# A transformer block with attention, block-quantised feed-forward layers and product-key experts

A Trainium2 kernel in raw Bass, and a series of changes to it. Each change is traced through the code, then its result is given.

The kernel runs one program per engine and orders the programs with named semaphores. Its central loop makes 64 passes, four chunks of feed-forward weights times 16 candidate shrinks. In each pass the vector engine (even g) or the scalar engine (odd g) rounds into qy, the vector engine clips into qr, and the tensor engine subtracts the weight magnitudes in PSUM. The scalar engine then squares into qd, gpsimd folds into qf, and the vector engine sums into err. Attention and feed-forward work is interleaved in this loop, the buffers from qy to err have two slots each, and e_up is loaded into EU, which lies on the memory released by QP, once reduced reaches 64.

## The inputs

The reference program's inputs, by name, type and shape:

~~~text
x: float32 [4, 256, 256]
ctx_1024: float32 [4, 256, 128]
fside_BxS2xS2_0: float32 [4, 256, 256]
L0_xattn_Wq: float32 [128, 128]
L0_xattn_bq: float32 [128]
L0_xattn_Wk: float32 [128, 128]
L0_xattn_bk: float32 [128]
L0_ffn_w_fc: float32 [1024, 256]
L0_ffn_w_proj: float32 [256, 1024]
L1_ffn_Wq: float32 [256, 512]
L1_ffn_keys: float32 [4, 128, 2, 64]
L1_ffn_e_down: float32 [2048, 256]
L1_ffn_e_up: float32 [2048, 256]
~~~

## The kernel

This version passes the check below. Parts that the changes do not touch are left out, as marked.

~~~python
from contextlib import ExitStack
import concourse.bass as bass
import numpy as np
from concourse import mybir
ALU = mybir.AluOpType
ACT = mybir.ActivationFunctionType
F32 = mybir.dt.float32
F32R = mybir.dt.float32r
BF16 = mybir.dt.bfloat16
U32 = mybir.dt.uint32
AX = mybir.AxisListType
P = 128
MAGIC = 12582912.0
LN_EPS = 1e-5
SQ_EPS = 1e-6
SQ_MAX = 127.0
TB_BLOCK = 64
TB_MAX = 15.0
TB_FLOOR = 1e-8
SHRINKS = [float(np.float32(s)) for s in np.linspace(0.4, 1.0, 16)]
SHRINK_STEP = 0.04
STEPS = [round(s / SHRINK_STEP) for s in SHRINKS]
MAGIC_BF = 192.0
NOT_BEST = 9.0
def build(nc, x, ctx_1024, fside, wq0, bq0, wk0, bk0, w_fc, w_proj, wq1, keys, e_down, e_up, out):
    B, S, D = x.shape
    C = ctx_1024.shape[2]
    HID = w_fc.shape[0]
    H, NK, _, DK = keys.shape
    E = e_down.shape[0]
    K = 8
    NT = B * S // P
    TPB = S // P
    EROWS = E // NK
    NS = len(SHRINKS)
    CH = 1024
    NBLK = CH // TB_BLOCK
    NCH = 2 * HID * D // P // CH
    NU = NCH * NS
    ctx = ExitStack()
    with ctx:
        def sb(name, shape, dt=F32):
            return ctx.enter_context(nc.sbuf_tensor(name, shape, dt))
        def sem(name):
            return ctx.enter_context(nc.semaphore(name))
        X = sb("X", [P, NT, D])
        CTX = sb("CTX", [P, NT, C])
        GUW = sb("GUW", [P, NT, D])
        ctxT = sb("ctxT", [P, B * S])
        XN = sb("XN", [P, NT, D])
        with nc.sbuf_tensor("QP", [P, 2, 2, CH], F32R) as QP:
            pass
        EU = sb("EU", [P, EROWS, D])
        EDT = sb("EDT", [P, 2, E])
        keysT = sb("keysT", [P, H, NK])
        WQ1 = sb("WQ1", [P, 2, H * 2 * DK])
        ident = sb("ident", [P, P])
        identb = sb("identb", [P, P], BF16)
        nidentr = sb("nidentr", [P, P], F32R)
        ones = sb("ones", [P, P])
        magic_bf = sb("magic_bf", [P, 1])
        nmagic = sb("nmagic", [P, 1])
        lneps = sb("lneps", [P, 1])
        stab = sb("stab", [P, 1, NS])
        slot16 = sb("slot16", [P, 1])
        iota8 = sb("iota8", [P, 1, K])
        stats = sb("stats", [P, NT, 6])
        mv = sb("mv", [P, NT, 2])
        rstd = sb("rstd", [P, NT])
        s_slack = sb("s_slack", [P, 1])
        bq = sb("bq", [P, 1])
        bk = sb("bk", [P, 1])
        ARENA = 33 * 1024
        arena = sb("arena", [P, ARENA])
        def cut(at, n, dt=F32):
            v = arena[:, at:at + n]
            return v if dt == F32 else v.bitcast(dt)
        KI = 1024
        W = cut(0, 4 * KI)
        W1T = cut(4 * KI, 2 * KI).rearrange("p (k o) -> p k o", k=2)
        W2T = cut(6 * KI, 2 * KI).rearrange("p (k o) -> p k o", k=HID // P)
        h2T = cut(8 * KI, 8 * KI).rearrange("p (k t) -> p k t", k=HID // P)
        xnT = cut(16 * KI, 2 * KI).rearrange("p (k t) -> p k t", k=2)
        qu = cut(18 * KI, 2 * CH).rearrange("p (s n) -> p s n", s=2)
        qy = cut(20 * KI, CH, BF16).rearrange("p (s n) -> p s n", s=2)
        qr = cut(21 * KI, CH, BF16).rearrange("p (s n) -> p s n", s=2)
        qd = cut(22 * KI, 2 * CH).rearrange("p (s n) -> p s n", s=2)
        qf = cut(28 * KI, CH).rearrange("p (s b n) -> p s b n", s=2, b=NBLK)
        stepI = cut(31 * KI, CH, BF16).rearrange("p (j c) -> p j c", j=NS)
        qt = cut(32 * KI, CH)
        ED = cut(24 * KI, 4 * KI).rearrange("p (e d) -> p e d", e=EROWS)
        KY = cut(28 * KI, 512).rearrange("p (h c) -> p h c", h=H)
        W0 = cut(28 * KI + 512, 512).rearrange("p (w c) -> p w c", w=4)
        hr = cut(29 * KI, 1024).rearrange("p (s n) -> p s n", s=2)
        err = cut(30 * KI, 2 * NBLK * NS).rearrange("p (s b j) -> p s b j", s=2, b=NBLK)
        errm = cut(30 * KI + 512, NBLK * NS).rearrange("p (b j) -> p b j", b=NBLK)
        qs = cut(30 * KI + 768, 10 * NBLK).rearrange("p (s b) -> p s b", s=10)
        qkT = cut(8 * KI, 2 * KI).rearrange("p (w t) -> p w t", w=2)
        att = cut(10 * KI, 2 * KI).rearrange("p (n m) -> p n m", n=NT)
        attT = cut(12 * KI, 2 * KI).rearrange("p (n m) -> p n m", n=NT)
        xs = cut(0, 2 * KI).rearrange("p (n d) -> p n d", n=NT)
        ws = cut(2 * KI, 2 * KI).rearrange("p (n d) -> p n d", n=NT)
        xwq = cut(4 * KI, 2 * KI, BF16).rearrange("p (b w n d) -> p b w n d", b=B, w=2, n=2)
# ... lines 104 to 114 left out
        G = cut(0, 8 * KI).rearrange("p (s e t) -> p s e t", s=2, e=EROWS)
        PR = cut(8 * KI, 4 * KI).rearrange("p (s e t) -> p s e t", s=2, e=EROWS)
# ... lines 117 to 152 left out
        coef = sb("coef", [P, H, K])
        cres = sb("cres", [P, H, K])
        pack = sb("pack", [P, 5, H * K], BF16)
        packT = sb("packT", [P, 5, H * K], BF16)
        pair = [ctx.enter_context(nc.psum_tensor(f"pair{i}", [P, 1024], F32)) for i in range(4)]
        bank = [pair[i // 2][:, i % 2 * 512:i % 2 * 512 + 512] for i in range(8)]
        def bk2(i):
            return bank[i][:, :].rearrange("p (a n) -> p a n", a=2)
        ld = {n: sem("ld_" + n) for n in ("x", "ctx", "guw", "w0", "b0", "wfc", "wproj", "wq1", "keys", "ed", "eu")}
        s_const = sem("s_const")
        s_pool = sem("s_pool")
        s_dve = sem("s_dve")
        s_act = sem("s_act")
        names = """w0T_t w0T_e ctxT_t ctxT_e keyT_t keyT_e qk_t qk_e energy_t negmax probs_exp probs xT_t xT_e
            attT_t attT_e attn_t x1 ln1_var ln1_std ln1 guwT_t guwT_e ln2_var ln2_std ln2 x2T_t x2T_e edT_t edT_e
            scaled absolute part1 part2 y_act y_dve clipped diff squared folded reduced wquant wT_t wT_e f1_t f1_e hsq f2_t x2
            ln3_var ln3_std ln3 c_xT_t c_ratio c_root c_diag c_bc_t c_pre c_quant c_qT_t c_qT_e c_h_t c_wsb c_h
            c_silu c_a c_aT_t c_ratio2 c_root2 c_diag2 c_bc2_t c_pre2 c_quant2 c_q2T_t c_q2T_e c_y_t c_wsb2 x3
            ln4_var ln4_std ln4 d_xT_t d_xT_e d_q_t d_q_e d_sim_t d_simread d_g_t d_g_e d_onehot d_c_t d_c_e
            d_up_t d_y stored0 stored1""".split()
        s = {n: sem("s_" + n) for n in names}
        block = ctx.enter_context(nc.Block())
        def on_act(g):
            return 0 < g < NU and g % 2 == 1
        @block.sync
        def _(sp):
            sp.dma_start(CTX[:, :, :], ctx_1024.rearrange("b (n p) c -> p (b n) c", p=P)).then_inc(ld["ctx"], 16)
            sp.dma_start(W0[:, 0, :], wq0).then_inc(ld["w0"], 16)
            sp.dma_start(W0[:, 1, :], wk0).then_inc(ld["w0"], 16)
            sp.dma_start(bq[:, :], bq0.rearrange("(p o) -> p o", o=1)).then_inc(ld["b0"], 16)
            sp.dma_start(bk[:, :], bk0.rearrange("(p o) -> p o", o=1)).then_inc(ld["b0"], 16)
            sp.dma_start(X[:, :, :], x.rearrange("b (n p) d -> p (b n) d", p=P)).then_inc(ld["x"], 16)
            sp.dma_start(W[:, 0:2 * CH].rearrange("p (n d) -> p n d", d=D),
                         w_fc.rearrange("(n p) d -> p n d", p=P)).then_inc(ld["wfc"], 16)
            sp.dma_start(KY, keys.rearrange("h k a d -> k h (a d)")).then_inc(ld["keys"], 16)
            sp.dma_start(GUW[:, :, :], fside.rearrange("b (n p) d -> p (b n) d", p=P)).then_inc(ld["guw"], 16)
            sp.dma_start(W[:, 2 * CH:4 * CH].rearrange("p (n d) -> p n d", d=HID),
                         w_proj.rearrange("(n p) d -> p n d", p=P)).then_inc(ld["wproj"], 16)
            sp.dma_start(ED, e_down.rearrange("(n p) d -> p n d", p=P)).then_inc(ld["ed"], 16)
            sp.dma_start(WQ1[:, :, :], wq1.rearrange("(n p) c -> p n c", p=P)).then_inc(ld["wq1"], 16)
            sp.wait_ge(s["reduced"], NU)
            sp.dma_start(EU[:, :, :], e_up.rearrange("(n p) d -> p n d", p=P)).then_inc(ld["eu"], 16)
            ov = out.rearrange("b (n p) d -> (b n) p d", p=P)
            for t in range(NT):
                sp.wait_ge(s["d_y"], t + 1)
                sp.dma_start(ov[t], yo[:, t % 2, :]).then_inc(s[f"stored{t % 2}"], 16)
            for i in range(2):
                sp.wait_ge(s[f"stored{i}"], 16 * (NT // 2))
        @block.gpsimd
        def _(pool):
            n = [0]
            def link(ins):
                n[0] += 1
                ins.then_inc(s_pool, 1)
                pool.wait_ge(s_pool, n[0])
            link(pool.memset(ident[:, :], 0.0))
            link(pool.affine_select(out=ident[:, :], in_=ident[:, :], compare_op=ALU.not_equal, fill=1.0, base=0,
                                    pattern=[[-1, P]], channel_multiplier=1))
            pool.tensor_copy(identb[:, :], ident[:, :])
            pool.tensor_scalar(nidentr[:, :], ident[:, :], -1.0, None, ALU.mult)
            pool.memset(ones[:, :], 1.0)
            pool.memset(nmagic[:, :], -MAGIC)
            pool.memset(magic_bf[:, :], MAGIC_BF)
            pool.memset(lneps[:, :], LN_EPS)
            for j in range(NS):
                last = pool.memset(stab[:, 0, j:j + 1], SHRINKS[j])
            link(last)
            for q in range(4):
                link(pool.memset(slot16[32 * q:32 * q + 32, :], 16.0 * q))
            link(pool.iota(iota8[:, 0, :], pattern=[[1, K]], base=0, channel_multiplier=0,
                           allow_small_or_imprecise_dtypes=True))
            link(pool.memset(s_slack[:, :], 0.0))
            pool.memset(s_slack[:, :], 0.0).then_inc(s_const, 1)
            def square_hidden(i):
                m, half = i // 2, i % 2
                pool.wait_ge(s["f1_e"], i + 1)
                pool.tensor_tensor(h2T[:, m, half * 512:half * 512 + 512], hr[:, i % 2, :], hr[:, i % 2, :],
                                   ALU.mult).then_inc(s["hsq"], 1)
            def split(c):
                pool.wait_ge(s["part1"], c + 1)
                pool.tensor_tensor(QP[:, c % 2, 1, :], qu[:, c % 2, :], QP[:, c % 2, 0, :].bitcast(F32), ALU.subtract
                                   ).then_inc(s["part2"], 1)
            split(0)
            for g in range(NU):
                pool.wait_ge(s["squared"], g + 1)
                if g >= 2:
                    pool.wait_ge(s["reduced"], g - 1)
                sq = qd[:, g % 2, :].rearrange("p (b n) -> p b n", b=NBLK)
                pool.tensor_tensor(qf[:, g % 2], sq[:, :, 0:32], sq[:, :, 32:64], ALU.add).then_inc(s["folded"], 1)
                if g % NS == 8 and g // NS + 1 < NCH:
                    split(g // NS + 1)
                if 27 <= g < 35:
                    square_hidden(g - 27)
                if 43 <= g < 51:
                    square_hidden(g - 35)
            pool.wait_ge(s["x3"], B)
            pool.iota(iotaJ, pattern=[[1, 64], [0, 32]], base=0, channel_multiplier=0,
                      allow_small_or_imprecise_dtypes=True)
            pool.iota(iotaI, pattern=[[1, P], [0, 32]], base=0, channel_multiplier=0,
                      allow_small_or_imprecise_dtypes=True).then_inc(s_const, 1)
        @block.tensor
        def _(pe):
            def t4(dst, src, idn):
                for k in range(2):
                    for n in range(2):
                        last = pe.transpose(dst[:, k, n * P:n * P + P], src[:, n, k * P:k * P + P], idn)
                return last
            pe.wait_ge(s_const, 1)
            pe.wait_ge(ld["ctx"], 16)
            for i in range(2):
                for n in range(4):
                    last = pe.transpose(bank[1 + i][:, n * P:n * P + P], CTX[:, 4 * i + n, :], ident[:, :])
                last.then_inc(s["ctxT_t"], 1)
            pe.wait_ge(ld["w0"], 32)
            for w in range(2):
                last = pe.transpose(bank[0][:, w * P:w * P + P], W0[:, w, :], ident[:, :])
            last.then_inc(s["w0T_t"], 1)
            pe.wait_ge(ld["keys"], 16)
            for h in range(H):
                last = pe.transpose(bank[3][:, h * P:h * P + P], KY[:, h, :], ident[:, :])
            last.then_inc(s["keyT_t"], 1)
            pe.wait_ge(s["w0T_e"], 1)
            pe.wait_ge(s["ctxT_e"], 2)
            pe.wait_ge(s["keyT_e"], 1)
            for w in range(2):
                for half in range(2):
                    pe.matmul(bank[2 * w + half][:, :], W0[:, 2 + w, :], ctxT[:, half * 512:half * 512 + 512],
                              start=True, stop=True).then_inc(s["qk_t"], 1)
            pe.wait_ge(s["qk_e"], 4)
# ... lines 282 to 287 left out
            def x_transposed(b):
                pe.wait_ge(s["ln1"], b + 1)
                pe.wait_ge(s["probs_exp"], b + 1)
                t4(bk2(b), XN[:, 2 * b:2 * b + 2, :], ident[:, :]).then_inc(s["xT_t"], 1)
            def probs_transposed(b):
                pe.wait_ge(s["probs"], b + 1)
                pe.wait_ge(s["xT_e"], b + 1)
                t4(bk2(b), att[:, 2 * b:2 * b + 2, :], ident[:, :]).then_inc(s["attT_t"], 1)
            def attend(b):
                pe.wait_ge(s["attT_e"], b + 1)
                for n in range(2):
                    for k in range(2):
                        at = b * S + n * P
                        last = pe.matmul(bk2(b)[:, n, :], xnT[:, k, at:at + P], attT[:, 2 * b + k, :],
                                         start=(k == 0), stop=(k == 1))
                last.then_inc(s["attn_t"], 1)
            def gate_weights_transposed(b):
                pe.wait_ge(ld["guw"], 16)
                pe.wait_ge(s["x1"], b + 1)
                t4(bk2(b), GUW[:, 2 * b:2 * b + 2, :], ident[:, :]).then_inc(s["guwT_t"], 1)
            def x1_transposed(b):
                pe.wait_ge(s["guwT_e"], b + 1)
                pe.wait_ge(s["ln2"], b + 1)
                t4(bk2(b), XN[:, 2 * b:2 * b + 2, :], ident[:, :]).then_inc(s["x2T_t"], 1)
            def e_down_transposed(i):
                pe.wait_ge(ld["ed"], 16)
                if i < 4:
                    pe.wait_ge(s["x2T_e"], i + 1)
                else:
                    pe.wait_ge(s["edT_e"], i - 3)
                t4(bk2(i % 4), ED[:, 2 * i:2 * i + 2, :], ident[:, :]).then_inc(s["edT_t"], 1)
            def w_transposed(c):
                pe.wait_ge(s["wquant"], c + 1)
                pe.wait_ge(s["edT_e"], EROWS // 2)
                for i in range(2):
                    if c:
                        pe.wait_ge(s["wT_e"], 2 * c - 1 + i)
                    if c < 2:
                        src = W[:, c * CH + i * 512:c * CH + i * 512 + 512].rearrange("p (n d) -> p n d", n=2)
                        t4(bk2(i), src, ident[:, :]).then_inc(s["wT_t"], 1)
                    else:
                        for k in range(4):
                            at = c * CH + (4 * i + k) * P
                            last = pe.transpose(bank[i][:, k * P:k * P + P], W[:, at:at + P], ident[:, :])
                        last.then_inc(s["wT_t"], 1)
            def ffn1(i):
                m, half = i // 2, i % 2
                pe.wait_ge(s["wT_e"], 2 if i < 8 else 4)
                if i >= 2:
                    pe.wait_ge(s["f1_e"], i - 1)
                for k in range(2):
                    last = pe.matmul(bank[2 + i % 2], W1T[:, k, m * P:m * P + P],
                                     xnT[:, k, half * 512:half * 512 + 512], start=(k == 0), stop=(k == 1))
                last.then_inc(s["f1_t"], 1)
            for g in range(NU):
                c, j = g // NS, g % NS
                pe.wait_ge(s["part2"], c + 1)
                pe.wait_ge(s["clipped"], g + 1)
                if g >= 2:
                    pe.wait_ge(s["squared"], g - 1)
                for half in range(2):
                    cols = slice(half * 512, half * 512 + 512)
                    pe.matmul(bank[4 + 2 * (g % 2) + half], stepI[:, j, :], qr[:, g % 2, cols], start=True, stop=False)
                for part in range(2):
                    for half in range(2):
                        cols = slice(half * 512, half * 512 + 512)
                        last = pe.matmul(bank[4 + 2 * (g % 2) + half], nidentr[:, :], QP[:, c % 2, part, cols],
                                         start=False, stop=(part == 1))
                last.then_inc(s["diff"], 1)
                for b in range(B):
                    if g == 3:
                        x_transposed(b)
                    if g == 6:
                        probs_transposed(b)
                    if g == 8:
                        attend(b)
                    if g == 11:
                        gate_weights_transposed(b)
                    if g == 14:
                        x1_transposed(b)
                    if g == 16:
                        e_down_transposed(b)
                    if g == 18:
# ... lines 371 to 375 left out
                if 41 <= g < 49:
                    ffn1(g - 33)
            w_transposed(NCH - 1)
            pe.wait_ge(s["wT_e"], 8)
            pe.wait_ge(s["hsq"], 16)
            for b in range(B):
                if b < 2:
                    pe.wait_ge(s["squared"], NU - 1)
                else:
                    pe.wait_ge(s["squared"], NU)
                for n in range(2):
                    at = b * S + n * P
                    for k in range(HID // P):
                        last = pe.matmul(bk2(4 + b)[:, n, :], h2T[:, k, at:at + P], W2T[:, k, :],
                                         start=(k == 0), stop=(k == HID // P - 1))
                last.then_inc(s["f2_t"], 1)
            for b in range(B):
                pe.wait_ge(s["ln3"], b + 1)
                t4(bk2(b), XN[:, 2 * b:2 * b + 2, :], ident[:, :]).then_inc(s["c_xT_t"], 1)
            for b in range(B):
                pe.wait_ge(s["c_diag"], b + 1)
                pe.wait_ge(s["x2"], b + 1)
                for k in range(2):
                    for r in range(2):
# ... lines 400 to 419 left out
            for b in range(B):
                pe.wait_ge(s["c_a"], b + 1)
                for n in range(2):
                    last = pe.transpose(bank[b][:, n * P:n * P + P], av[:, 2 * b + n, :], ident[:, :])
                last.then_inc(s["c_aT_t"], 1)
            for b in range(B):
# ... lines 426 to 446 left out
            def pre(b):
                pe.wait_ge(s["ln4"], b + 1)
                if b:
                    pe.wait_ge(s["d_q_e"], 2 * b)
                t4(bk2(6), XN[:, 2 * b:2 * b + 2, :], ident[:, :]).then_inc(s["d_xT_t"], 1)
                pe.wait_ge(s["d_xT_e"], b + 1)
                for i in range(2):
# ... lines 454 to 461 left out
            def sims(b, n):
                t = 2 * b + n
                pe.wait_ge(s["d_q_e"], 2 * b + 2)
                if t:
                    pe.wait_ge(s["d_simread"], t)
                for h in range(H):
                    for a in range(2):
                        last = pe.matmul(bank[a][:, h * NK:h * NK + NK],
                                         qT4[a * DK:a * DK + DK, b % 2, h, n * P:n * P + P],
                                         keysT[a * DK:a * DK + DK, h, :], start=True, stop=True)
                last.then_inc(s["d_sim_t"], 1)
            def experts(b, lo, hi_):
                for i in range(lo, hi_):
                    g = 8 * b + i
                    if g >= 2:
                        pe.wait_ge(s["d_g_e"], g - 1)
                    for r in range(2):
                        for k in range(2):
                            at = (2 * i + r) * P
                            last = pe.matmul(bk2(4 + i % 2)[:, r, :], EDT[:, k, at:at + P], xT4[:, b % 2, k, :],
                                             start=(k == 0), stop=(k == 1))
                    last.then_inc(s["d_g_t"], 1)
# ... lines 484 to 496 left out
            def up(b, n):
                t = 2 * b + n
                pe.wait_ge(s["d_c_e"], 4 * t + 4)
                if t:
                    pe.wait_ge(s["d_y"], t)
                for e in range(EROWS):
                    last = pe.matmul(bk2(7)[:, n, :], PR[:, n, e, :], EU[:, e, :], start=(e == 0),
                                     stop=(e == EROWS - 1))
                last.then_inc(s["d_up_t"], 1)
# ... lines 506 to 524 left out
        def _(act):
            act.wait_ge(s_const, 1)
            for i in range(2):
                act.wait_ge(s["ctxT_t"], i + 1)
                act.copy(ctxT[:, i * 512:i * 512 + 512], bank[1 + i][:, :]).then_inc(s["ctxT_e"], 1)
            act.wait_ge(s["w0T_t"], 1)
            act.copy(W0[:, 2:4, :], bank[0][:, 0:2 * P].rearrange("p (w c) -> p w c", w=2)).then_inc(s["w0T_e"], 1)
            act.wait_ge(s["keyT_t"], 1)
            act.copy(keysT[:, :, :], bank[3].rearrange("p (h c) -> p h c", h=H)).then_inc(s["keyT_e"], 1)
            act.wait_ge(ld["b0"], 32)
            for w in range(2):
                for half in range(2):
                    act.wait_ge(s["qk_t"], 2 * w + half + 1)
                    act.activation(qkT[:, w, half * 512:half * 512 + 512], bank[2 * w + half], ACT.Identity,
                                   bias=(bq, bk)[w][:, 0:1]).then_inc(s["qk_e"], 1)
            def std(b, n, name):
                act.wait_ge(s[name + "_var"], b + 1)
                act.activation(rstd[:, n * b:n * b + n], mv[:, n * b:n * b + n, 1], ACT.Sqrt,
                               bias=lneps[:, 0:1]).then_inc(s[name + "_std"], 1)
            def exponentials(b):
                act.wait_ge(s["negmax"], b + 1)
                for n in range(2):
                    last = act.activation(att[:, 2 * b + n, :], bk2(b)[:, n, :], ACT.Exp,
                                          bias=nmax[:, 2 * b + n:2 * b + n + 1],
                                          accum_out=esum[:, 2 * b + n:2 * b + n + 1])
                last.then_inc(s["probs_exp"], 1)
            def x_out(b):
                act.wait_ge(s["xT_t"], b + 1)
                act.copy(xnT[:, :, b * S:b * S + S], bk2(b)).then_inc(s["xT_e"], 1)
            def probs_out(b):
                act.wait_ge(s["attT_t"], b + 1)
                act.copy(attT[:, 2 * b:2 * b + 2, :], bk2(b)).then_inc(s["attT_e"], 1)
            def x1_out(b):
                act.wait_ge(s["x2T_t"], b + 1)
                act.copy(xnT[:, :, b * S:b * S + S], bk2(b)).then_inc(s["x2T_e"], 1)
            def e_down_out(i):
                act.wait_ge(s["edT_t"], i + 1)
                act.copy(EDT[:, :, i * S:i * S + S], bk2(i % 4)).then_inc(s["edT_e"], 1)
            def weights_out(c):
                for i in range(2):
                    act.wait_ge(s["wT_t"], 2 * c + i + 1)
                    if c < 2:
                        at = c * 512 + i * 256
                        act.copy(W1T[:, :, at:at + 256], bk2(i)).then_inc(s["wT_e"], 1)
                    else:
                        act.copy(W2T[:, 4 * i:4 * i + 4, (c - 2) * P:(c - 1) * P],
                                 bank[i].rearrange("p (k o) -> p k o", k=4)).then_inc(s["wT_e"], 1)
            def relu(i):
                act.wait_ge(s["f1_t"], i + 1)
                if i >= 2:
                    act.wait_ge(s["hsq"], i - 1)
                act.activation(hr[:, i % 2, :], bank[2 + i % 2], ACT.Relu).then_inc(s["f1_e"], 1)
            def parts(c):
                act.wait_ge(s["scaled"], c + 1)
                act.activation(qu[:, c % 2, :], qu[:, c % 2, :], ACT.Abs).then_inc(s["absolute"], 1)
                act.wait_ge(s["absolute"], c + 1)
                act.copy(QP[:, c % 2, 0, :], qu[:, c % 2, :]).then_inc(s["part1"], 1)
            def scale_round(g):
                if g >= 2:
                    act.wait_ge(s["clipped"], g - 1)
                act.activation(qy[:, g % 2, :], qu[:, g // NS % 2, :], ACT.Identity, bias=magic_bf[:, 0:1],
                               scale=1.0 / STEPS[g % NS]).then_inc(s["y_act"], 1)
            std(0, NT, "ln1")
            parts(0)
            for b in range(B):
                exponentials(b)
            for g in range(NU):
                if on_act(g + 1):
                    scale_round(g + 1)
                act.wait_ge(s["diff"], g + 1)
                if g >= 2:
                    act.wait_ge(s["folded"], g - 1)
                act.activation(qd[:, g % 2, :], pair[2 + g % 2][:, :], ACT.Square).then_inc(s["squared"], 1)
                for b in range(B):
                    if g == 3:
# ... lines 600 to 608 left out
                    if g == 18:
                        e_down_out(4 + b)
                if g % NS == 8 and g // NS + 1 < NCH:
                    parts(g // NS + 1)
                if g in (22, 38, 54):
# ... lines 614 to 616 left out
                if 42 <= g < 50:
                    relu(g - 34)
            weights_out(NCH - 1)
            for b in range(B):
                std(b, 2, "ln3")
# ... lines 622 to 629 left out
            for b in range(B):
                act.wait_ge(s["c_qT_t"], b + 1)
                act.copy(xwT[:, b].rearrange("p w k t -> p (w k t)"), bank[b][:, :].bitcast(BF16)
                         ).then_inc(s["c_qT_e"], 1)
            for b in range(B):
                act.wait_ge(s["c_h_t"], b + 1)
                act.copy(wsb[:, b, :], bank[4 + b][:, 0:256]).then_inc(s["c_wsb"], 1)
            for b in range(B):
                act.wait_ge(s["c_h"], b + 1)
# ... lines 639 to 651 left out
            for b in range(B):
                act.wait_ge(s["c_y_t"], b + 1)
                act.copy(wsb[:, b, :], bank[4 + b][:, 0:256]).then_inc(s["c_wsb2"], 1)
            for b in range(B):
                std(b, 2, "ln4")
            def queries(b):
                act.wait_ge(s["d_xT_t"], b + 1)
                act.copy(xT4[:, b % 2], bk2(6)).then_inc(s["d_xT_e"], 1)
                for i in range(2):
                    act.wait_ge(s["d_q_t"], 2 * b + i + 1)
                    act.copy(qT4[:, b % 2, 2 * i:2 * i + 2, :], bk2(6)).then_inc(s["d_q_e"], 1)
            def gate(b, lo, hi_):
                for i in range(lo, hi_):
                    g = 8 * b + i
                    act.wait_ge(s["d_g_t"], g + 1)
                    if b >= 2:
                        act.wait_ge(s["d_c_e"], 8 * (b - 1))
                    act.activation(G[:, b % 2, 2 * i:2 * i + 2, :], bk2(4 + i % 2), ACT.Silu).then_inc(s["d_g_e"], 1)
# ... lines 670 to 676 left out
        def _(dve):
            n = [0]
            def link(ins):
                n[0] += 1
                ins.then_inc(s_dve, 1)
                dve.wait_ge(s_dve, n[0])
            def ln_stats(b, nt, name):
                for t in range(nt * b, nt * b + nt):
                    ins = dve.bn_stats(stats[:, t, :], X[:, t, :])
                link(ins)
                for t in range(nt * b, nt * b + nt):
                    ins = dve.bn_aggr(mv[:, t, :], stats[:, t, :])
                ins.then_inc(s[name + "_var"], 1)
            def ln_apply(b, nt, name):
# ... lines 691 to 695 left out
                for t in range(nt * b, nt * b + nt):
                    ins = dve.tensor_scalar(XN[:, t, :], X[:, t, :], mv[:, t, 0:1], rstd[:, t:t + 1],
                                            ALU.subtract, ALU.mult)
                    if nt == NT and t % 2:
                        ins.then_inc(s[name], 1)
# ... lines 701 to 704 left out
            def blocks(v):
                return v.rearrange("p (b n) -> p b n", n=TB_BLOCK)
            def spread(v):
                return v.unsqueeze(2).to_broadcast([P, NBLK, TB_BLOCK])
            def prepare(c):
                w = blocks(W[:, c * CH:c * CH + CH])
                dve.wait_ge(ld["wfc"] if c < 2 else ld["wproj"], 16)
                link(dve.tensor_reduce(amax, w, AX.X, ALU.max, apply_absolute_value=True))
                link(dve.tensor_scalar(base[:, c % 2, :], amax, TB_FLOOR, float(np.float32(1.0 / TB_MAX)),
                                       ALU.max, ALU.mult))
                link(dve.reciprocal(rbase, base[:, c % 2, :]))
                link(dve.tensor_scalar(rbase, rbase, 1.0 / SHRINK_STEP, None, ALU.mult))
                dve.tensor_tensor(blocks(qu[:, c % 2, :]), w, spread(rbase), ALU.mult).then_inc(s["scaled"], 1)
            def quantise(c):
                w = blocks(W[:, c * CH:c * CH + CH])
                e = err[:, c % 2]
                dve.wait_ge(s["reduced"], (c + 1) * NS)
                link(dve.tensor_reduce(errmin, e, AX.X, ALU.min))
                link(dve.tensor_tensor(errm, e, errmin.unsqueeze(2).to_broadcast([P, NBLK, NS]), ALU.is_gt))
                link(dve.scalar_tensor_tensor(errm, errm, NOT_BEST, stab[:, :, :].to_broadcast([P, NBLK, NS]),
                                              ALU.mult, ALU.max))
                link(dve.tensor_reduce(best, errm, AX.X, ALU.min))
                link(dve.tensor_tensor(scale, base[:, c % 2, :], best, ALU.mult))
                link(dve.reciprocal(rscale, scale))
                t = blocks(qt)
                link(dve.tensor_tensor(t, w, spread(rscale), ALU.mult))
                link(dve.tensor_scalar(qt, qt, TB_MAX, -TB_MAX, ALU.min, ALU.max))
                link(dve.tensor_scalar(qt, qt, MAGIC, MAGIC, ALU.add, ALU.subtract))
                link(dve.tensor_tensor(t, t, spread(scale), ALU.mult))
                link(dve.tensor_tensor(t, t, w, ALU.subtract))
                dve.tensor_tensor(w, w, t, ALU.add).then_inc(s["wquant"], 1)
            def scale_round(g):
                dve.wait_ge(s["absolute"], g // NS + 1)
                if g >= 2:
                    dve.wait_ge(s["clipped"], g - 1)
                dve.tensor_scalar(qy[:, g % 2, :], qu[:, g // NS % 2, :], 1.0 / STEPS[g % NS], MAGIC_BF,
                                  ALU.mult, ALU.add).then_inc(s["y_dve"], 1)
            def clip(g):
                ys = [u for u in range(g + 1) if on_act(u) == on_act(g)]
                dve.wait_ge(s["y_act" if on_act(g) else "y_dve"], len(ys))
                if g >= 2:
                    dve.wait_ge(s["diff"], g - 1)
                dve.tensor_scalar(qr[:, g % 2, :], qy[:, g % 2, :], MAGIC_BF + TB_MAX, MAGIC_BF, ALU.min,
                                  ALU.subtract).then_inc(s["clipped"], 1)
            def sum_error(g):
                dve.wait_ge(s["folded"], g + 1)
                dve.tensor_reduce(err[:, g // NS % 2, :, g % NS], qf[:, g % 2], AX.X, ALU.add
                                  ).then_inc(s["reduced"], 1)
            dve.wait_ge(s_const, 1)
            for j in range(NS):
                dve.tensor_scalar(stepI[:, j, :], ident[:, :], float(STEPS[j]), None, ALU.mult)
            dve.wait_ge(ld["x"], 16)
            ln_stats(0, NT, "ln1")
# ... lines 758 to 764 left out
            for g in range(NU):
# ... lines 766 to 770 left out
                if g == 3:
                    for b in range(B):
                        dve.wait_ge(s["probs_exp"], b + 1)
                        link(dve.reciprocal(rsum[:, 2 * b:2 * b + 2], esum[:, 2 * b:2 * b + 2]))
                        for t in (2 * b, 2 * b + 1):
                            ins = dve.tensor_scalar(att[:, t, :], att[:, t, :], rsum[:, t:t + 1], None, ALU.mult)
                        ins.then_inc(s["probs"], 1)
                if g == 5:
# ... lines 779 to 789 left out
                if g == 12:
# ... lines 791 to 795 left out
                    for b in range(B):
                        ln_apply(b, 2, "ln2")
                if g % NS == 6 and g // NS + 1 < NCH:
                    prepare(g // NS + 1)
                if g % NS == 3 and g >= NS:
                    quantise(g // NS - 1)
            for g in range(NU - 3, NU):
                sum_error(g)
            quantise(NCH - 1)
            for b in range(B):
                dve.wait_ge(s["f2_t"], b + 1)
                xb = X[:, 2 * b:2 * b + 2, :]
                dve.tensor_tensor(xb, xb, bk2(4 + b), ALU.add).then_inc(s["x2"], 1)
                dve.wait_ge(s["x2"], b + 1)
                ln_stats(b, 2, "ln3")
            for b in range(B):
# ... lines 812 to 827 left out
            def row_scales(m, inv):
                link(dve.tensor_scalar(m, m, SQ_EPS, float(np.float32(1.0 / SQ_MAX)), ALU.max, ALU.mult))
                link(dve.reciprocal(inv, m))
# ... lines 831 to 902 left out
            def route(t):
# ... lines 904 to 943 left out
                link(dve.transpose(packT[:, :, :].rearrange("p f k -> p (f k)"),
                                   pack[:, :, :].rearrange("p f k -> p (f k)")))
                def over(f, cols):
                    return packT[:, f, :].unsqueeze(1).to_broadcast([P, cols, 32])
                if t:
# ... lines 949 to 954 left out
            def weigh(t):
                b, i = t // 2, t % 2
                dve.wait_ge(s["d_g_e"], 8 * b + 8)
                if t >= 2:
                    dve.wait_ge(s["d_up_t"], t - 1)
                gv = G[:, b % 2, :, i * P:i * P + P].rearrange("p e (s g) -> p g s e", s=4)
                pv = PR[:, i, :, :].rearrange("p e (s g) -> p g s e", s=4)
                for q in range(4):
                    dve.wait_ge(s["d_c_t"], 4 * t + q + 1)
                    cv = bank[2 + q % 2][:, :].rearrange("p (g s e) -> p g s e", g=8, s=4)
                    dve.tensor_tensor(pv[:, 8 * q:8 * q + 8], cv, gv[:, 8 * q:8 * q + 8], ALU.mult
                                      ).then_inc(s["d_c_e"], 1)
            def result(t):
                dve.wait_ge(s["d_up_t"], t + 1)
                if t >= 2:
                    dve.wait_ge(s[f"stored{t % 2}"], 16 * (t // 2))
                dve.tensor_tensor(yo[:, t % 2, :], X[:, t, :], bk2(7)[:, t % 2, :], ALU.add).then_inc(s["d_y"], 1)
# ... lines 972 to 977 left out
_INS = ["x", "ctx_1024", "fside_BxS2xS2_0", "L0_xattn_Wq", "L0_xattn_bq", "L0_xattn_Wk", "L0_xattn_bk",
        "L0_ffn_w_fc", "L0_ffn_w_proj", "L1_ffn_Wq", "L1_ffn_keys", "L1_ffn_e_down", "L1_ffn_e_up"]
def kernel(**inputs):
# ... lines 981 to 986 left out
    for name in _INS:
        a = _np.ascontiguousarray(inputs[name])
        arrays[f"in_{name}_dram"] = a
        args.append(nc.dram_tensor(f"in_{name}_dram", a.shape, _mybir.dt.from_np(a.dtype), kind="ExternalInput").ap())
    out = nc.dram_tensor("out_dram", (4, 256, 256), _mybir.dt.float32, kind="ExternalOutput").ap()
# ... lines 992 to 995 left out
~~~

## The check

Each version is built for the chip and then run in the instruction-level simulator with its race detector on. The run must end, and the outputs must be finite and agree with the reference within bounds. A version can fail by a data race (a PSUM bank conflict among them), a semaphore race, a deadlock, NaN or inf, wrong values, a read of memory that it has not written, or a refusal by the build. The simulator fills memory that was never written with NaN and refuses most reads of bytes that still belong to an earlier tile.

## Change 1, to the kernel above

~~~diff
--- before.py
+++ after.py
@@ -48,15 +48,13 @@
         GUW = sb("GUW", [P, NT, D])
         ctxT = sb("ctxT", [P, B * S])
         XN = sb("XN", [P, NT, D])
-        with nc.sbuf_tensor("QP", [P, 2, 2, CH], F32R) as QP:
-            pass
         EU = sb("EU", [P, EROWS, D])
         EDT = sb("EDT", [P, 2, E])
         keysT = sb("keysT", [P, H, NK])
         WQ1 = sb("WQ1", [P, 2, H * 2 * DK])
         ident = sb("ident", [P, P])
         identb = sb("identb", [P, P], BF16)
-        nidentr = sb("nidentr", [P, P], F32R)
+        nidentb = sb("nidentb", [P, P], BF16)
         ones = sb("ones", [P, P])
         magic_bf = sb("magic_bf", [P, 1])
         nmagic = sb("nmagic", [P, 1])
@@ -85,7 +83,9 @@
         qy = cut(20 * KI, CH, BF16).rearrange("p (s n) -> p s n", s=2)
         qr = cut(21 * KI, CH, BF16).rearrange("p (s n) -> p s n", s=2)
         qd = cut(22 * KI, 2 * CH).rearrange("p (s n) -> p s n", s=2)
-        qf = cut(28 * KI, CH).rearrange("p (s b n) -> p s b n", s=2, b=NBLK)
+        EUf = EU[:, :, :].rearrange("p e d -> p (e d)")
+        qp = EUf[:, 0:3 * CH].bitcast(BF16).rearrange("p (s c n) -> p s c n", s=2, c=3)
+        qf = EUf[:, 3 * CH:4 * CH].rearrange("p (s b n) -> p s b n", s=2, b=NBLK)
         stepI = cut(31 * KI, CH, BF16).rearrange("p (j c) -> p j c", j=NS)
         qt = cut(32 * KI, CH)
         ED = cut(24 * KI, 4 * KI).rearrange("p (e d) -> p e d", e=EROWS)
@@ -165,7 +165,7 @@
         s_act = sem("s_act")
         names = """w0T_t w0T_e ctxT_t ctxT_e keyT_t keyT_e qk_t qk_e energy_t negmax probs_exp probs xT_t xT_e
             attT_t attT_e attn_t x1 ln1_var ln1_std ln1 guwT_t guwT_e ln2_var ln2_std ln2 x2T_t x2T_e edT_t edT_e
-            scaled absolute part1 part2 y_act y_dve clipped diff squared folded reduced wquant wT_t wT_e f1_t f1_e hsq f2_t x2
+            scaled absolute part1 rest1 part2 part3 y_act y_dve clipped diff squared folded reduced wquant wT_t wT_e f1_t f1_e hsq f2_t x2
             ln3_var ln3_std ln3 c_xT_t c_ratio c_root c_diag c_bc_t c_pre c_quant c_qT_t c_qT_e c_h_t c_wsb c_h
             c_silu c_a c_aT_t c_ratio2 c_root2 c_diag2 c_bc2_t c_pre2 c_quant2 c_q2T_t c_q2T_e c_y_t c_wsb2 x3
             ln4_var ln4_std ln4 d_xT_t d_xT_e d_q_t d_q_e d_sim_t d_simread d_g_t d_g_e d_onehot d_c_t d_c_e
@@ -209,7 +209,7 @@
             link(pool.affine_select(out=ident[:, :], in_=ident[:, :], compare_op=ALU.not_equal, fill=1.0, base=0,
                                     pattern=[[-1, P]], channel_multiplier=1))
             pool.tensor_copy(identb[:, :], ident[:, :])
-            pool.tensor_scalar(nidentr[:, :], ident[:, :], -1.0, None, ALU.mult)
+            pool.tensor_scalar(nidentb[:, :], ident[:, :], -1.0, None, ALU.mult)
             pool.memset(ones[:, :], 1.0)
             pool.memset(nmagic[:, :], -MAGIC)
             pool.memset(magic_bf[:, :], MAGIC_BF)
@@ -230,8 +230,10 @@
                                    ALU.mult).then_inc(s["hsq"], 1)
             def split(c):
                 pool.wait_ge(s["part1"], c + 1)
-                pool.tensor_tensor(QP[:, c % 2, 1, :], qu[:, c % 2, :], QP[:, c % 2, 0, :].bitcast(F32), ALU.subtract
-                                   ).then_inc(s["part2"], 1)
+                pool.tensor_tensor(qt, qu[:, c % 2, :], qp[:, c % 2, 0, :], ALU.subtract).then_inc(s["rest1"], 1)
+                pool.wait_ge(s["part2"], c + 1)
+                pool.tensor_tensor(qp[:, c % 2, 2, :], qt, qp[:, c % 2, 1, :], ALU.subtract
+                                   ).then_inc(s["part3"], 1)
             split(0)
             for g in range(NU):
                 pool.wait_ge(s["squared"], g + 1)
@@ -341,18 +343,18 @@
                 last.then_inc(s["f1_t"], 1)
             for g in range(NU):
                 c, j = g // NS, g % NS
-                pe.wait_ge(s["part2"], c + 1)
+                pe.wait_ge(s["part3"], c + 1)
                 pe.wait_ge(s["clipped"], g + 1)
                 if g >= 2:
                     pe.wait_ge(s["squared"], g - 1)
                 for half in range(2):
                     cols = slice(half * 512, half * 512 + 512)
                     pe.matmul(bank[4 + 2 * (g % 2) + half], stepI[:, j, :], qr[:, g % 2, cols], start=True, stop=False)
-                for part in range(2):
+                for part in range(3):
                     for half in range(2):
                         cols = slice(half * 512, half * 512 + 512)
-                        last = pe.matmul(bank[4 + 2 * (g % 2) + half], nidentr[:, :], QP[:, c % 2, part, cols],
-                                         start=False, stop=(part == 1))
+                        last = pe.matmul(bank[4 + 2 * (g % 2) + half], nidentb[:, :], qp[:, c % 2, part, cols],
+                                         start=False, stop=(part == 2))
                 last.then_inc(s["diff"], 1)
                 for b in range(B):
                     if g == 3:
@@ -578,7 +580,9 @@
                 act.wait_ge(s["scaled"], c + 1)
                 act.activation(qu[:, c % 2, :], qu[:, c % 2, :], ACT.Abs).then_inc(s["absolute"], 1)
                 act.wait_ge(s["absolute"], c + 1)
-                act.copy(QP[:, c % 2, 0, :], qu[:, c % 2, :]).then_inc(s["part1"], 1)
+                act.copy(qp[:, c % 2, 0, :], qu[:, c % 2, :]).then_inc(s["part1"], 1)
+                act.wait_ge(s["rest1"], c + 1)
+                act.copy(qp[:, c % 2, 1, :], qt).then_inc(s["part2"], 1)
             def scale_round(g):
                 if g >= 2:
                     act.wait_ge(s["clipped"], g - 1)
@@ -727,6 +731,8 @@
                 link(dve.tensor_tensor(scale, base[:, c % 2, :], best, ALU.mult))
                 link(dve.reciprocal(rscale, scale))
                 t = blocks(qt)
+                if c + 1 < NCH:
+                    dve.wait_ge(s["part3"], c + 2)
                 link(dve.tensor_tensor(t, w, spread(rscale), ALU.mult))
                 link(dve.tensor_scalar(qt, qt, TB_MAX, -TB_MAX, ALU.min, ALU.max))
                 link(dve.tensor_scalar(qt, qt, MAGIC, MAGIC, ALU.add, ALU.subtract))
~~~

The change replaces QP's two float32r parts with three bf16 parts in qp, puts qp and qf in EU, and uses qt as scratch in split. Two things are to be checked: whether split and quantise never hold qt at the same time in any chunk, and whether every read of qp and qf precedes the e_up DMA into EU.

quantise(c) runs on the vector engine at g = 16c + 19 for c = 0, 1, 2, and quantise(3) after the loop. split(c + 1) runs on gpsimd at g = 16c + 8. The new `dve.wait_ge(s["part3"], c + 2)` precedes quantise's first write of qt, and part3 reaches c + 2 when split(c + 1) has done its last read. Conversely, split(c + 2) writes qt after part1 at c + 3, which needs scaled at c + 3 from prepare(c + 2). That runs at g = 16c + 22, behind quantise(c) on a queue that the Trainium skill's PSUM page calls strict FIFO, and its four link() waits separate the two. quantise(3) follows split(3), because quantise(2) waited for part3 at 4. qt has one holder at a time.

qp fills words 0 to 3071 of EU and qf words 3072 to 4095. The DMA waits for reduced at 64. sum_error(63) waits for folded at 64, that fold for squared at 64, and that Square for diff at 64, attached to the last matmul on qp. split(3) ended before those matmuls, which wait for part3 at 4. Every read precedes the DMA.

Verdict: it passes the check.

Result: the version passed the check.

## Change 2, on top of change 1

~~~diff
--- before.py
+++ after.py
@@ -5,7 +5,6 @@
 ALU = mybir.AluOpType
 ACT = mybir.ActivationFunctionType
 F32 = mybir.dt.float32
-F32R = mybir.dt.float32r
 BF16 = mybir.dt.bfloat16
 U32 = mybir.dt.uint32
 AX = mybir.AxisListType
@@ -343,7 +342,7 @@
                 last.then_inc(s["f1_t"], 1)
             for g in range(NU):
                 c, j = g // NS, g % NS
-                pe.wait_ge(s["part3"], c + 1)
+                pe.wait_ge(s["part2"], c + 1)
                 pe.wait_ge(s["clipped"], g + 1)
                 if g >= 2:
                     pe.wait_ge(s["squared"], g - 1)
~~~

The change drops the name F32R and makes the tensor engine's g loop wait on part2 instead of part3. Two things are to be checked: whether at g = 0 the matmuls on qp[:, 0, 2, :] follow split(0)'s write of it, and whether in each later chunk another semaphore chain orders those matmuls after split(c)'s last write.

split(0) has two gpsimd steps. The first writes qt and raises rest1; the scalar engine copies qt into qp[:, 0, 1, :] and raises part2. Only then, after `pool.wait_ge(s["part2"], c + 1)`, does the second step write qp[:, 0, 2, :] and raise part3. At g = 0 the tensor engine now waits for part2 at 1, the same event that releases that write, and for clipped at 1. clip(0) depends on scale_round(0) and absolute, neither of which follows the second step. The matmuls of part = 2 read qp[:, 0, 2, :] with only the first step of split(0) known to be complete.

For c = 1, 2, 3, split(c) runs at g = 16c - 8. At g = 16c the tensor engine waits for squared at 16c - 1, the Square of g = 16c - 2, which waited for folded at 16c - 3. That fold, of g = 16c - 4, is queued behind split(c), and the Trainium skill's PSUM page calls gpsimd's queue strict FIFO. Later chunks are ordered without part3; at g = 0 no such chain exists, so read and write race.

Verdict: it fails with a data race.

Result: the version failed with a data race.

~~~text
RaceCondition: Single-core race (core 0)
READ(EU) without proper synchronization with prior op WRITE(EU) which is Pool instruction #38, but this READ is only synchronized with Pool instructions through #37.
Prior Instruction I-131 :  PL TensorTensor wait:S[s_part2]>=1 out=[dt.bfloat16@EU_set+2048:[[8192, 128], [1, 1024]]] in=[dt.float32@arena_set+32768:[[33792, 128], [1, 1024]], dt.bfloat16@EU_set+1024:[[8192, 128], [1, 1024]]] op=AluOpType.subtract  update:S[s_part3]++1
Current Instruction I-413 :  PE Matmult out=[dt.float32@pair2_set:[[1024, 128], [1, 512]]] in=[dt.bfloat16@EU_set+2048:[[8192, 128], [1, 512]], dt.bfloat16@nidentb_set:[[128, 128], [1, 128]]] start_tensor_calc=False stop_tensor_calc=True tile_size=(128, 128) tile_position=(0, 0) 
~~~

## Change 3, on top of change 1

~~~diff
--- before.py
+++ after.py
@@ -5,7 +5,6 @@
 ALU = mybir.AluOpType
 ACT = mybir.ActivationFunctionType
 F32 = mybir.dt.float32
-F32R = mybir.dt.float32r
 BF16 = mybir.dt.bfloat16
 U32 = mybir.dt.uint32
 AX = mybir.AxisListType
@@ -741,8 +740,6 @@
                 dve.tensor_tensor(w, w, t, ALU.add).then_inc(s["wquant"], 1)
             def scale_round(g):
                 dve.wait_ge(s["absolute"], g // NS + 1)
-                if g >= 2:
-                    dve.wait_ge(s["clipped"], g - 1)
                 dve.tensor_scalar(qy[:, g % 2, :], qu[:, g // NS % 2, :], 1.0 / STEPS[g % NS], MAGIC_BF,
                                   ALU.mult, ALU.add).then_inc(s["y_dve"], 1)
             def clip(g):
~~~

The change drops the name F32R and removes the wait on clipped from the vector engine's scale_round. Two things are to be checked: whether scale_round(g) still writes qy[:, g % 2, :] only after clip(g - 2) has read it, and whether the qy slot that the vector engine's scale_round writes is accessed by no other engine in the g loop.

scale_round(2) and clip(0) are both vector instructions on qy[:, 0, :]: clip(0) reads it into qr, and scale_round(2) overwrites it. What is left in scale_round(2) is `dve.wait_ge(s["absolute"], g // NS + 1)`, a wait for 1 that scale_round(0) had already passed. clip(2) waits for y_dve at 2, so scale_round(2) stands ahead of it, and clip(2) is the first clip to wait on diff. clip(0) and clip(1) wait only for y_dve and y_act at 1, which say nothing of clip(0)'s completion. The three sum_error calls after the loop show a lag of three passes, so sum_error(0) does not come in between either. No semaphore carries the order of the read and the overwrite.

on_act(g) is true for odd g, so the scalar engine writes only slot 1, and slot 0 belongs to the vector engine alone. Both stand on the vector engine's queue, but the Trainium skill's VectorE page says that an op which is not held starts before the pipe of the op ahead has emptied, so queue order alone does not settle it. The race detector asks for a semaphore between the two, and none is left.

Verdict: it fails with a data race.

Result: the version failed with a data race.

~~~text
RaceCondition: Single-core race (core 0)
WRITE(arena) without proper synchronization with prior op READ(arena) which is DVE instruction #52, but this WRITE is only synchronized with DVE instructions through #51.
Prior Instruction I-3568 : DVE TensorScalarPtr wait:S[s_y_dve]>=1 out=[dt.bfloat16@arena_set+43008:[[67584, 128], [1, 1024]]] in=[dt.bfloat16@arena_set+40960:[[67584, 128], [1, 1024]], 207, 192] op0=AluOpType.min reverse0=False op1=AluOpType.subtract reverse1=False apply_transpose=False is_tensor_scalar_addr=False is_scalar_tensor_tensor=False is_tensor_tensor_scan=False negate_second_output=False  update:S[s_clipped]++1
[cut]
~~~
